# A change to a kernel

A Trainium2 kernel in raw Bass. Each change is traced through the code before it is run; then its result is given, and at the end why.

## The inputs

From the reference program:

~~~python
kernel_name = 'mk_seq_postln_d1_jaxref_r8_bf76f9'
_drawn_inputs = setup_inputs
def setup_inputs(seed: int=0):
    np.random.seed(seed)
    _w = jnp.asarray
    def _L0_attn_setup():
        import jax, jax.numpy as jnp
        import numpy as np
        DIM = 128
        HEADS = 16
        HEAD_DIM = DIM // HEADS
        FEAT = 32
        B, N = (4, 512)
        def _elu1(x):
            return jnp.where(x > 0, x + 1.0, jnp.exp(x))
        key = jax.random.key(seed)
        k_x, k_qkv, k_proj, k_wo, k_bo = jax.random.split(key, 5)
        x = jax.random.normal(k_x, (B, N, DIM), dtype=jnp.float32)
        w_qkv = jax.random.normal(k_qkv, (DIM, 3 * DIM), dtype=jnp.float32) * (1.0 / np.sqrt(DIM))
        proj_matrix = jax.random.normal(k_proj, (HEADS, HEAD_DIM, FEAT), dtype=jnp.float32) * (1.0 / np.sqrt(HEAD_DIM))
        w_out = jax.random.normal(k_wo, (DIM, DIM), dtype=jnp.float32) * (1.0 / np.sqrt(DIM))
        b_out = jax.random.normal(k_bo, (DIM,), dtype=jnp.float32) * 0.01
        return {'x': x, 'w_qkv': w_qkv, 'proj_matrix': proj_matrix, 'w_out': w_out, 'b_out': b_out}
    _L0_attn_in = _L0_attn_setup()
    def _L0_ffn_setup():
        import jax, jax.numpy as jnp
        import numpy as np
        EPS = 1e-12
        def _l2norm(v):
            n = jnp.sqrt(jnp.sum(v * v, axis=-1, keepdims=True))
            return v / jnp.maximum(n, EPS)
        key = jax.random.key(seed)
        ks = jax.random.split(key, 6)
        B, S, D, F, E = (2, 256, 128, 512, 8)
        std = 0.02
        return {'x': jax.random.normal(ks[0], (B, S, D), jnp.float32), 'Wp': jax.random.normal(ks[1], (D, D), jnp.float32) * (1.0 / np.sqrt(D)), 'sim_matrix': jax.random.normal(ks[2], (E, D), jnp.float32) * std, 'temperature': jnp.asarray(1.0, jnp.float32), 'W1': jax.random.normal(ks[3], (E, D, F), jnp.float32) * (1.0 / np.sqrt(D)), 'b1': jnp.zeros((E, F), jnp.float32), 'W2': jax.random.normal(ks[4], (E, F, D), jnp.float32) * (1.0 / np.sqrt(F)), 'b2': jnp.zeros((E, D), jnp.float32)}
    _L0_ffn_in = _L0_ffn_setup()
    _d = {'L0_attn_x': _L0_attn_in['x'], 'L0_attn_w_qkv': _L0_attn_in['w_qkv'], 'L0_attn_proj_matrix': _L0_attn_in['proj_matrix'], 'L0_attn_w_out': _L0_attn_in['w_out'], 'L0_attn_b_out': _L0_attn_in['b_out'], 'L0_ffn_Wp': _L0_ffn_in['Wp'], 'L0_ffn_sim_matrix': _L0_ffn_in['sim_matrix'], 'L0_ffn_temperature': _L0_ffn_in['temperature'], 'L0_ffn_W1': _L0_ffn_in['W1'], 'L0_ffn_b1': _L0_ffn_in['b1'], 'L0_ffn_W2': _L0_ffn_in['W2'], 'L0_ffn_b2': _L0_ffn_in['b2']}
    _x0 = _d['L0_attn_x']
    _d['L0_attn_x'] = jax.random.normal(jax.random.fold_in(jax.random.key(seed), 1), (8, 512, 128), dtype=_x0.dtype)
    del _x0
    return _d
def setup_inputs(seed=0):
    import zlib
    import numpy as np
    out = dict(_drawn_inputs(seed))
    spreads = {'L0_ffn_b1': (0.0, 0.1), 'L0_ffn_b2': (0.0, 0.1)}
    factors = {}
    for name, (base, spread) in spreads.items():
        noise = np.random.default_rng([zlib.crc32(name.encode()), seed]).standard_normal(out[name].shape)
        drawn = base * np.exp(spread * noise) if base else spread * noise
        out[name] = jnp.asarray(drawn.astype(out[name].dtype))
    for name, factor in factors.items():
        out[name] = (out[name] * factor).astype(out[name].dtype)
    return out
~~~

## The kernel

This version passes the check below. Parts that the changes do not touch are left out, as marked.

~~~python
from contextlib import ExitStack
import concourse.bass as bass
from concourse import mybir
F32 = mybir.dt.float32
F32R = mybir.dt.float32r
BF16 = mybir.dt.bfloat16
U32 = mybir.dt.uint32
I32 = mybir.dt.int32
ALU = mybir.AluOpType
ACT = mybir.ActivationFunctionType
AX = mybir.AxisListType
def build_layer(nc, x, w_qkv, proj_matrix, w_out, b_out, wp, sim, temperature, w1, b1, w2, b2, out, comb_dram):
    SEQS, N, D = x.shape
    HEADS, HD, FEAT = proj_matrix.shape
    E, _, F = w1.shape
    P = 128
    T = N // P
    NF = HEADS * FEAT
    FC = NF // P
    HC = HEADS // FC
    VW = HD + 1
    KC = HC * VW
    CH = F // P
    GW = D + E
    TOP = 8
    LN_EPS, DEN_EPS, NORM_EPS = 1e-5, 1e-8, 1e-12
    assert D == P and N == 512 and NF == 512 and F == 512
    XW = D + 4
    PAIRS = 2 * SEQS * N
    CAP = SEQS * N + P
    NT = PAIRS // P + E - 1
    EARLY = 3
    N1 = -(-(2 * N * EARLY - E * (P - 1)) // P)
    N2 = NT - N1
    SEGS = SEQS * E
    BIG = 1.0e9
    MAGIC = 12582912.0
    HALF_UP = 127.0 / 128 - 63.5 / 128
    HALF_DOWN = -63.5 / 128
    BW = F + D
    XR = 8
    YR = 4
    LOOK = 4
    def last_tile(s):
        return min(2 * N // P * (max(s, EARLY - 1) + 1) + E - 1, NT - 1)
    PE_TAIL = {0: "num_gate6", 2: "attnT", 4: "mix", 6: "rank6_x2T", 8: "gate7", 11: "rank7"}
    ACT_TAIL = {1: "squares6", 3: "attnT", 4: "tanh6", 7: "x2_high", 9: "squares7", 11: "tanh7"}
    DVE_TAIL = {1: "heads_guard6", 3: "top6", 5: "stats", 6: "rows", 7: "route6_x2_low", 9: "guard7", 10: "top7",
                12: "route7"}
    POOL_TAIL = {2: "norm6", 5: "ln1", 7: "scatter6", 10: "norm7", 12: "scatter7"}
    C_AT = {0: 38, 1: 40, 2: 42, 3: 46, 4: 54, 5: 62, 6: 70}
    with ExitStack() as ctx:
        def sb(name, shape, dt=F32):
            return ctx.enter_context(nc.sbuf_tensor(name, shape, dt))
        def sem(name):
            return ctx.enter_context(nc.semaphore(name))
        xs_dram = nc.dram_tensor("routed_rows", (E * CAP, XW), F32, kind="Internal").ap()
        y_dram = nc.dram_tensor("expert_rows", (PAIRS, D), F32, kind="Internal").ap()
        ident = sb("ident", [P, P])
        tri, ones_b = sb("tri", [P, P], BF16), sb("ones_b", [P, P], BF16)
# ... lines 61 to 64 left out
        minus_half = sb("minus_half", [P, T])
# ... lines 66 to 106 left out
        x2 = sb("x2", [P, SEQS * T, XW])
# ... lines 108 to 115 left out
        probs = sb("probs", [P, SEQS, T, 2])
# ... lines 117 to 144 left out
        pad_row = sb("pad_row", [P, E], I32)
        pad_rows = sb("pad_rows", [P, XW])
        pad_rows_i = pad_rows[:, :].bitcast(I32)
        xt = sb("xt", [P, XR, XW])
        xt_u = xt[:, :, :].rearrange("p r w -> p (r w)").bitcast(U32).rearrange("p (r w) -> p r w", w=XW)
        xtT = sb("xtT", [P, 2, P])
        h = sb("h", [P, 2, F])
        y_sb = sb("y_sb", [P, YR, D])
        yb = sb("yb", [P, 2, T, 2, D])
        z = sb("z", [P, 2, T, D])
        pre = sb("pre", [P, 2, F])
        st2, mv2 = sb("st2", [P, T, 6]), sb("mv2", [P, T, 2])
        ve2, rs2, nm2 = sb("ve2", [P, T]), sb("rs2", [P, T]), sb("nm2", [P, T])
        pair = [ctx.enter_context(nc.psum_tensor(f"pair{i}", [P, 2, N], F32)) for i in range(2)]
        B = [pair[0][:, 0, :], pair[0][:, 1, :], pair[1][:, 0, :], pair[1][:, 1, :]]
        B += [ctx.enter_context(nc.psum_tensor(f"bank{i}", [P, N], F32))[:, :] for i in range(4, 8)]
        s_in_qkv, s_in_wo, s_in_gate, s_in_bias, s_in_w2 = (
            sem("s_in_" + n) for n in ("qkv", "wo", "gate", "bias", "w2"))
        s_in_w1 = sem("s_in_w1")
        s_const = sem("s_const")
        s_dest = sem("s_dest")
        s_ones = sem("s_ones")
# ... lines 167 to 187 left out
        s_list1, s_tab1 = sem("s_list1"), sem("s_tab1")
        s_list2, s_tab2, s_pad_row = sem("s_list2"), sem("s_tab2"), sem("s_pad_row")
        s_pads = sem("s_pads")
        s_xt = [sem(f"s_xt{i}") for i in range(XR)]
        s_tT, s_tT_sb = sem("s_tT"), sem("s_tT_sb")
        s_up, s_b1, s_hT, s_gelu = sem("s_up"), sem("s_b1"), sem("s_hT"), sem("s_gelu")
        s_down, s_y = sem("s_down"), sem("s_y")
        s_ysc = [sem(f"s_ysc{i}") for i in range(YR)]
        s_yb = [sem("s_yb0"), sem("s_yb1")]
        s_z, s_ln2, s_rs2, s_nm2, s_norm = sem("s_z"), sem("s_ln2"), sem("s_rs2"), sem("s_nm2"), sem("s_norm")
        s_out = [sem("s_out0"), sem("s_out1")]
        x_view = x.rearrange("s (p t) d -> s p t d", t=T)
        out_view = out.rearrange("s (p t) d -> s p t d", t=T)
        y_view = y_dram.rearrange("(s p t k) d -> s p t k d", p=P, t=T, k=2)
        def cols(t):
            return slice(t * P, (t + 1) * P)
        def wait_if(eng, semaphore, value):
            if value > 0:
                eng.wait_ge(semaphore, value)
        def listed(i):
            return (tab1, i) if i < N1 else (tab2, i - N1)
        def wait_listed(eng, i):
            if i == 0:
                eng.wait_ge(s_tab1, 1)
            if i == N1:
                eng.wait_ge(s_tab2, 1)
        block = ctx.enter_context(nc.Block())
        @block.sync
        def _(sp):
            def load_x(s):
                wait_if(sp, s_xT, s - 1)
                wait_if(sp, s_xb, s - 1)
                sp.dma_start(x_tok[:, s % 2, :, :], x_view[s]).then_inc(s_x_in[s % 2], 16)
            def load_tile(i):
                wait_listed(sp, i)
                if i == 0:
                    sp.wait_ge(s_sc0, 64 * EARLY)
                    sp.wait_ge(s_sc1, 64 * EARLY)
                if i == N1:
                    sp.wait_ge(s_sc0, 64 * SEQS)
                    sp.wait_ge(s_sc1, 64 * SEQS)
                    sp.wait_ge(s_pads, 16 * E)
                if i >= XR:
                    sp.wait_ge(s_ysc[(i - XR) % YR], 16 * ((i - XR) // YR + 1))
                tab, j = listed(i)
                row = sp.value_load(tab[j:j + 1, 2:3], min_val=0, max_val=E * CAP - P)
                sp.dma_start(xt[:, i % XR, :], xs_dram[bass.ds(row, P), :]).then_inc(s_xt[i % XR], 16)
            def write_pads():
                sp.wait_ge(s_pad_row, 1)
                for e in range(E):
                    row = sp.value_load(pad_row[0:1, e:e + 1], min_val=0, max_val=E * CAP - P)
                    sp.dma_start(xs_dram[bass.ds(row, P), :], pad_rows[:, :]).then_inc(s_pads, 16)
            def load_y(s):
                for r in range(YR):
                    sp.wait_ge(s_ysc[r], 16 * ((last_tile(s) - r) // YR + 1))
                wait_if(sp, s_z, 3 * (s - 2) + 2)
                sp.dma_start(yb[:, s % 2, :, :, :], y_view[s]).then_inc(s_yb[s % 2], 16)
            def store(s):
                sp.wait_ge(s_norm, s + 1)
                sp.dma_start(out_view[s], z[:, s % 2, :, :]).then_inc(s_out[s % 2], 16)
            sp.dma_start(wqkv_raw[:, :], w_qkv).then_inc(s_in_qkv, 16)
            sp.dma_start(proj_raw[:, :], proj_matrix.rearrange("h i f -> (h i) f")).then_inc(s_in_qkv, 16)
            load_x(0)
            sp.dma_start(wo[:, :], w_out).then_inc(s_in_wo, 16)
            sp.dma_start(bo[:, :], b_out.partition_broadcast(P)).then_inc(s_in_wo, 16)
            sp.dma_start(wp_raw[:, :], wp).then_inc(s_in_gate, 16)
            sp.dma_start(sim_raw[:, :], sim).then_inc(s_in_gate, 16)
            sp.dma_start(sim_s[:, 0:1], temperature.partition_broadcast(E)).then_inc(s_in_gate, 16)
            load_x(1)
            sp.dma_start(w1_sb[:, :].rearrange("p (e f) -> p e f", e=E), w1.rearrange("e d f -> d e f"))\
                .then_inc(s_in_w1, 16)
            sp.dma_start(w2_sb[:, :].rearrange("p (e c d) -> p e c d", e=E, c=CH),
                         w2.rearrange("e (c p) d -> p e c d", p=P)).then_inc(s_in_w2, 16)
            sp.dma_start(bias_w[:, :, 0:F], b1.partition_broadcast(P)).then_inc(s_in_bias, 16)
            sp.dma_start(bias_w[:, :, F:BW], b2.partition_broadcast(P)).then_inc(s_in_bias, 16)
            for s in range(2, SEQS):
                load_x(s)
            for i in range(LOOK):
                load_tile(i)
            for i in range(NT + 8):
                if i + LOOK == N1:
                    write_pads()
                if i + LOOK < NT:
                    load_tile(i + LOOK)
                for s in range(SEQS - 1):
                    if i == C_AT[s] - 2:
                        load_y(s)
                    if i == C_AT[s] + 4:
                        store(s)
            load_y(SEQS - 1)
            store(SEQS - 1)
            sp.wait_ge(s_out[0], 16 * SEQS // 2)
            sp.wait_ge(s_out[1], 16 * SEQS // 2)
        @block.gpsimd
        def _(pool):
            def bias_x(s):
                pool.wait_ge(s_x_in[s % 2], 16 * (s // 2) + 16)
                wait_if(pool, s_ln1, 4 * (s - 2) + 1)
                nc.gpsimd.tensor_tensor(xb[:, s % 2, :, :], x_tok[:, s % 2, :, :],
                                        bo[:, :].unsqueeze(1).broadcast_to([P, T, D]), ALU.add).then_inc(s_xb, 1)
            def root_ln1(s):
                pool.wait_ge(s_ln1, 4 * s + 4)
                nc.gpsimd.tensor_tensor(rs1[:, :], ve1[:, :], minus_half[:, :], ALU.pow).then_inc(s_rs1, 1)
            def root_norm(s):
                pool.wait_ge(s_nc, s + 1)
                nc.gpsimd.tensor_tensor(inv_norm[:, :], norm_c[:, :], minus_half[:, :], ALU.pow).then_inc(s_in_norm, 1)
            def root_ln2(s):
                pool.wait_ge(s_ln2, 3 * s + 3)
                nc.gpsimd.tensor_tensor(rs2[:, :], ve2[:, :], minus_half[:, :], ALU.pow).then_inc(s_rs2, 1)
            def scatter_rows(s, k, semaphore):
                for t in range(T):
                    pool.indirect_dma_start(
                        out=xs_dram, out_offset=bass.IndirectOffsetOnAxis(ap=slot_of[:, s, t, k:k + 1], axis=0),
                        in_=x2[:, s * T + t, :], in_offset=None, bounds_check=E * CAP - 1, oob_is_err=False)\
                        .then_inc(semaphore, 16)
            def first_choice(s):
                pool.wait_ge(s_x2, s + 1)
                pool.wait_ge(s_slots, s + 1)
                wait_if(pool, s_sc0, 64 * s)
                scatter_rows(s, 0, s_sc0)
            def second_choice(s):
                pool.wait_ge(s_sc0, 64 * (s + 1))
                nc.gpsimd.iota(x2_i[:, s * T:(s + 1) * T, D], [[2, T]], base=2 * N * s + 1, channel_multiplier=2 * T)\
                    .then_inc(s_bump, 1)
                pool.wait_ge(s_bump, s + 1)
                wait_if(pool, s_sc1, 64 * s)
                scatter_rows(s, 1, s_sc1)
            def scatter_y(i):
                pool.wait_ge(s_y, i + 1)
                pool.indirect_dma_start(
                    out=y_dram, out_offset=bass.IndirectOffsetOnAxis(ap=xt_u[:, i % XR, D:D + 1], axis=0),
                    in_=y_sb[:, i % YR, :], in_offset=None, bounds_check=PAIRS - 1, oob_is_err=False)\
                    .then_inc(s_ysc[i % YR], 16)
            nc.gpsimd.memset(ident[:, :], 0.0).then_inc(s_const, 1)
            nc.gpsimd.memset(head_mask[:, :], 1.0).then_inc(s_const, 1)
            nc.gpsimd.memset(kv_mask[:, :], 1.0).then_inc(s_const, 1)
            nc.gpsimd.memset(minus_half[:, :], -0.5).then_inc(s_const, 1)
            nc.gpsimd.iota(iota_i[:, :, :, :], [[0, T], [0, 2], [1, E]], base=0, channel_multiplier=0)\
                .then_inc(s_const, 1)
            pool.wait_ge(s_const, 5)
            nc.gpsimd.affine_select(out=ident[:, :], in_=ident[:, :], compare_op=ALU.not_equal, fill=1.0, base=0,
                                    pattern=[[-1, P]], channel_multiplier=1).then_inc(s_const, 1)
# ... lines 330 to 332 left out
            nc.gpsimd.affine_select(out=kv_mask[:, :], in_=kv_mask[:, :], compare_op=ALU.is_ge, fill=0.0, base=0,
                                    pattern=[[-FEAT, HC]], channel_multiplier=1).then_inc(s_const, 1)
            pool.wait_ge(s_const, 9)
            nc.gpsimd.affine_select(out=head_mask[:, :], in_=head_mask[:, :], compare_op=ALU.is_ge, fill=0.0,
                                    base=HD - 1, pattern=[[HD, HEADS]], channel_multiplier=-1).then_inc(s_const, 1)
            nc.gpsimd.affine_select(out=kv_mask[:, :], in_=kv_mask[:, :], compare_op=ALU.is_ge, fill=0.0,
                                    base=FEAT - 1, pattern=[[FEAT, HC]], channel_multiplier=-1).then_inc(s_const, 1)
            pool.wait_ge(s_sim, 3)
            nc.gpsimd.tensor_tensor(sim_s[:, 2:3], sim_s[:, 1:2], minus_half[0:E, 0:1], ALU.pow).then_inc(s_sim_root, 1)
            pool.wait_ge(s_in_wo, 32)
            bias_x(0)
            nc.gpsimd.memset(x2[:, :, D + 1:XW], 0.0).then_inc(s_dest, 1)
            nc.gpsimd.iota(x2_i[:, :, D], [[2 * N, SEQS], [2, T]], base=0, channel_multiplier=2 * T)\
                .then_inc(s_dest, 1)
# ... lines 347 to 356 left out
            nc.gpsimd.tensor_copy(seg_e[:, 0:SEQS, :], iota8[:, 0:1, 0, :].broadcast_to([P, SEQS, E]))\
                .then_inc(s_dest, 1)
            nc.gpsimd.tensor_scalar(e_cap[:, :], iota8[:, 0, 0, :], float(CAP), None, ALU.mult).then_inc(s_dest, 1)
            pool.wait_ge(s_dest, 14)
            nc.gpsimd.affine_select(out=tri[:, :], in_=tri[:, :], compare_op=ALU.is_gt, fill=0.0, base=0,
                                    pattern=[[1, P]], channel_multiplier=-1).then_inc(s_dest, 1)
# ... lines 363 to 370 left out
                if q >= 0:
                    root_norm(q)
                if r >= 0:
                    root_ln1(r)
                if s + 1 < SEQS:
                    bias_x(s + 1)
                if q >= 0:
                    first_choice(q)
            second_choice(SEQS - 3)
            for i in range(NT + 8):
                at = POOL_TAIL.get(i)
                if at == "norm6":
                    root_norm(SEQS - 2)
                if at == "ln1":
                    root_ln1(SEQS - 1)
                if at == "scatter6":
                    first_choice(SEQS - 2)
                    second_choice(SEQS - 2)
                if at == "norm7":
                    root_norm(SEQS - 1)
                if at == "scatter7":
                    first_choice(SEQS - 1)
                    second_choice(SEQS - 1)
                if 0 <= i - 3 < NT:
                    scatter_y(i - 3)
                for s in range(SEQS - 1):
                    if i == C_AT[s] + 1:
                        root_ln2(s)
            root_ln2(SEQS - 1)
        @block.tensor
        def _(pe):
            def three(dst, w_hi, w_lo, m_hi, m_lo, start=True, stop=True):
                nc.tensor.matmul(dst, w_hi, m_hi, start=start, stop=False)
                nc.tensor.matmul(dst, w_hi, m_lo, start=False, stop=False)
                return nc.tensor.matmul(dst, w_lo, m_hi, start=False, stop=stop)
            def transpose_x(s):
                pe.wait_ge(s_x_in[s % 2], 16 * (s // 2) + 16)
                wait_if(pe, s_v_ext, s)
                for t in range(T):
                    mm = nc.tensor.transpose(B[4][:, cols(t)], x_tok[:, s % 2, t, :], ident[:, :])
                mm.then_inc(s_xT, 1)
            def values(s):
                pe.wait_ge(s_xT_lo, s + 1)
                for t in range(T):
                    mm = three(B[4][:, cols(t)], xT_hi[:, cols(t)], xT_lo[:, cols(t)], wv_hi[:, :], wv_lo[:, :])
                mm.then_inc(s_v, 1)
            def keys(s, i):
                if i == 0:
                    wait_if(pe, s_feat, 4 * s)
                else:
                    wait_if(pe, s_attn, s)
                for j in range(2):
                    t = cols(2 * i + j)
                    mm = three(pair[1 - i][:, j, :], xT_hi[:, t], xT_lo[:, t], wk_hi[:, :], wk_lo[:, :])
                mm.then_inc(s_pre, 1)
            def queries(s, i):
                pe.wait_ge(s_relu, 4 * s + i + 1)
                for j in range(2):
                    c = cols(2 * i + j)
                    mm = three(pair[1 - i][:, j, :], wq_hi[:, c], wq_lo[:, c], xT_hi[:, :], xT_lo[:, :])
                mm.then_inc(s_pre, 1)
            def sum_keys_values(s):
                pe.wait_ge(s_feat, 4 * s + 2)
                pe.wait_ge(s_v_ext, s + 1)
                wait_if(pe, s_pos, 4 * (s - 2) + 2)
                for c in range(FC):
                    for t in range(T):
                        mm = nc.tensor.matmul(B[5][:, c * KC:(c + 1) * KC], k_feat[:, t, cols(c)],
                                              v_ext[:, t, c * HC:(c + 1) * HC, :], start=(t == 0), stop=(t == T - 1))
                mm.then_inc(s_kv, 1)
            def numerators(s):
                pe.wait_ge(s_feat, 4 * s + 4)
                pe.wait_ge(s_kv_bd, s + 1)
                for t in range(T):
                    for c in range(FC):
                        at = (t % 2 * FC + c) * KC
                        mm = nc.tensor.matmul(B[t // 2][:, at:at + KC], q_feat[:, c, cols(t)],
                                              kv_bd[:, c, :, :], start=True, stop=True)
                mm.then_inc(s_num, 1)
            def transpose_attn(s):
                pe.wait_ge(s_attn, s + 1)
                for t in range(T):
                    mm = nc.tensor.transpose(B[6][:, cols(t)], attn[:, t, :, :].rearrange("p h i -> p (h i)"),
                                             ident[:, :])
                mm.then_inc(s_aT, 1)
            def mix_heads(s):
                pe.wait_ge(s_attnT, s + 1)
                wait_if(pe, s_scores, s)
                for t in range(T):
                    mm = nc.tensor.matmul(B[7][:, cols(t)], attnT[:, cols(t)], wo[:, :], start=True, stop=True)
                mm.then_inc(s_mix, 1)
            def transpose_x2(s):
                pe.wait_ge(s_x2, s + 1)
                for t in range(T):
                    mm = nc.tensor.transpose(B[6][:, cols(t)], x2[:, s * T + t, 0:D], ident[:, :])
                mm.then_inc(s_x2T, 1)
            def gate(s):
                pe.wait_ge(s_x2T_lo, s + 1)
                for t in range(T):
                    at = t % 2 * GW
                    mm = three(B[7 if t < 2 else 5][:, at:at + GW], x2T_hi[:, cols(t)], x2T_lo[:, cols(t)],
                               gate_hi[:, :], gate_lo[:, :])
                mm.then_inc(s_gate, 1)
            def rank(s):
                pe.wait_ge(s_member, s + 1)
                pe.wait_ge(s_dest, 15)
                W = (T + 1) * E
                nc.tensor.matmul(B[5][:, 0:W], tri[:, :], member[:, :, :].rearrange("p t e -> p (t e)"),
                                 start=True, stop=False)
                for t in range(T):
                    mm = nc.tensor.matmul(B[5][:, (t + 1) * E:W], ones_b[:, :],
                                          member[:, t:t + 1, :].broadcast_to([P, T - t, E]),
                                          start=False, stop=(t == T - 1))
                mm.then_inc(s_rank, 1)
            def keep_warm(n, bank):
                for _ in range(n):
                    nc.tensor.transpose(bank[:, 0:P], ident[:, :], ident[:, :])
# ... lines 488 to 536 left out
            def transpose_tile(i):
                pe.wait_ge(s_xt[i % XR], 16 * (i // XR) + 16)
                wait_if(pe, s_tT_sb, i)
                nc.tensor.transpose(B[4][:, 0:P], xt[:, i % XR, 0:D], ident[:, :]).then_inc(s_tT, 1)
# ... lines 541 to 552 left out
            def transpose_h(i):
                pe.wait_ge(s_b1, i + 1)
                wait_if(pe, s_gelu, i)
                for c in range(CH):
                    mm = nc.tensor.transpose(B[3][:, cols(c)], pre[:, i % 2, cols(c)], ident[:, :])
                mm.then_inc(s_hT, 1)
# ... lines 559 to 596 left out
        def _(act):
            def load_table(function):
                nc.scalar.activation(table_probe[:, :], minus_half[:, 0:1], function)
            def x_high(s):
                act.wait_ge(s_xT, s + 1)
                wait_if(act, s_pre, 4 * s)
                nc.scalar.activation(xT_hi[:, :], B[4], ACT.Copy).then_inc(s_xT_hi, 1)
            def exps(s, i):
                act.wait_ge(s_pre, 4 * s + i + 1)
                wait_if(act, s_feat, 4 * s + i - 1)
                src = pair[1 - i % 2][:, :, :].rearrange("p j n -> p (j n)")
                nc.scalar.activation(expo[:, i % 2, :], src, ACT.Exp)
                nc.scalar.activation(relu[:, i % 2, :], src, ACT.Relu).then_inc(s_relu, 1)
            def attention_T(s):
                act.wait_ge(s_aT, s + 1)
                wait_if(act, s_mix, s)
                nc.scalar.activation(attnT[:, :], B[6], ACT.Copy).then_inc(s_attnT, 1)
            def x2_high(s):
                act.wait_ge(s_x2T, s + 1)
                wait_if(act, s_gate, s)
                nc.scalar.activation(x2T_hi[:, :], B[6], ACT.Copy).then_inc(s_x2T_hi, 1)
            def square_norms(s):
                act.wait_ge(s_gate, s + 1)
                wait_if(act, s_nc, s)
                for t in range(T):
                    at = t % 2 * GW
                    ins = nc.scalar.activation(squares[:, t, :], B[7 if t < 2 else 5][:, at:at + D], ACT.Square,
                                               accum_out=norm_sq[:, t:t + 1])
                ins.then_inc(s_sq, 1)
            def gap_to_tanh(s):
                act.wait_ge(s_gap, s + 1)
                nc.scalar.activation(gap_tanh[:, :], gap[:, :], ACT.Tanh, scale=0.5).then_inc(s_tanh, 1)
            act.wait_ge(s_const, 11)
            load_table(ACT.Exp)
            act.wait_ge(s_wqkT_ps, 1)
            nc.scalar.activation(wqkT[:, :, :].rearrange("p i d -> p (i d)"), B[6][:, 0:2 * P], ACT.Copy)\
                .then_inc(s_wqkT, 1)
            nc.scalar.activation(wv_hi[:, :], wqkv_raw[:, 2 * D:3 * D], ACT.Copy).then_inc(s_fold_hi, 1)
            x_high(0)
            act.wait_ge(s_fold, 1)
            nc.scalar.activation(wk_hi[:, :], B[7], ACT.Copy).then_inc(s_fold_hi, 1)
            act.wait_ge(s_fold, 2)
            nc.scalar.activation(wq_hi[:, :], B[5], ACT.Copy).then_inc(s_fold_hi, 1)
            exps(0, 0)
            exps(0, 1)
            act.wait_ge(s_cols_ps, 1)
            nc.scalar.activation(simT[:, :], B[6][:, P:P + E], ACT.Copy).then_inc(s_cols, 1)
            nc.scalar.activation(gate_hi[:, 0:D], B[6][:, 0:D], ACT.Copy).then_inc(s_gw_hi, 1)
            exps(0, 2)
            exps(0, 3)
            act.wait_ge(s_gfold, 1)
            nc.scalar.activation(gate_hi[:, D:GW], B[7][:, 0:E], ACT.Copy).then_inc(s_gw_hi, 1)
            for s in range(1, SEQS):
# ... lines 650 to 663 left out
            x2_high(SEQS - 2)
            def take_tile(i):
                act.wait_ge(s_tT, i + 1)
                wait_if(act, s_up, i - 1)
                nc.scalar.activation(xtT[:, i % 2, :], B[4][:, 0:P], ACT.Copy).then_inc(s_tT_sb, 1)
            def gelu(i):
                act.wait_ge(s_hT, i + 1)
                wait_if(act, s_down, i - 1)
                nc.scalar.activation(h[:, i % 2, :], B[3], ACT.Gelu).then_inc(s_gelu, 1)
            def last_rows(s):
                act.wait_ge(s_nm2, s + 1)
                for t in range(T):
                    ins = nc.scalar.activation(z[:, s % 2, t, :], z[:, s % 2, t, :], ACT.Identity,
                                               scale=rs2[:, t:t + 1], bias=nm2[:, t:t + 1])
                ins.then_inc(s_norm, 1)
            for i in range(NT + 8):
                at = ACT_TAIL.get(i)
                if at == "squares6":
                    square_norms(SEQS - 2)
                if at == "attnT":
                    attention_T(SEQS - 1)
                if at == "tanh6":
                    gap_to_tanh(SEQS - 2)
                if at == "x2_high":
                    x2_high(SEQS - 1)
                if at == "squares7":
                    square_norms(SEQS - 1)
                if at == "tanh7":
                    gap_to_tanh(SEQS - 1)
                if i < NT:
                    take_tile(i)
                if 0 <= i - 2 < NT:
                    gelu(i - 2)
                for s in range(SEQS - 1):
                    if i == C_AT[s] + 2:
                        last_rows(s)
            last_rows(SEQS - 1)
        @block.vector
        def _(dve):
            def x_low(s):
                dve.wait_ge(s_xT_hi, s + 1)
                nc.vector.tensor_tensor(xT_lo[:, :], B[4], xT_hi[:, :].bitcast(F32), ALU.subtract).then_inc(s_xT_lo, 1)
            def take_values(s):
                dve.wait_ge(s_ones, 1)
                dve.wait_ge(s_v, s + 1)
                wait_if(dve, s_kv, s)
                nc.vector.tensor_copy(v_ext[:, :, :, 0:HD].rearrange("p t h i -> p (t h) i"),
                                      B[4].rearrange("p (g i) -> p g i", i=HD)).then_inc(s_v_ext, 1)
            def features(s, i):
# ... lines 713 to 719 left out
                nc.vector.scalar_tensor_tensor(
                    out=dst.rearrange("p j n -> p (j n)"), in0=expo[:, i % 2, :], scalar=1.0, in1=relu[:, i % 2, :],
                    op0=ALU.min, op1=ALU.add).then_inc(s_feat, 1)
            def mask_key_values(s):
                dve.wait_ge(s_kv, s + 1)
                wait_if(dve, s_num, s)
                nc.vector.tensor_tensor(kv_bd[:, :, :, :],
                                        B[5][:, 0:FC * KC].rearrange("p (c j i) -> p c j i", c=FC, j=HC),
                                        kv_mask[:, :].unsqueeze(1).unsqueeze(3).broadcast_to([P, FC, HC, VW]),
                                        ALU.mult).then_inc(s_kv_bd, 1)
            def normalize_heads(s):
                dve.wait_ge(s_num, s + 1)
                G = 2 * HEADS
                views = [B[i][:, 0:G * VW].rearrange("p (g i) -> p g i", i=VW) for i in range(2)]
                flat = den[:, :, :].rearrange("p t h -> p (t h)")
                for i, v in enumerate(views):
                    nc.vector.tensor_scalar(flat[:, i * G:(i + 1) * G], v[:, :, HD], DEN_EPS, None, ALU.add)\
                        .then_inc(s_den, 1)
                dve.wait_ge(s_den, 3 * s + 2)
                nc.vector.reciprocal(inv_den[:, :, :].rearrange("p t h -> p (t h)"), flat).then_inc(s_den, 1)
                dve.wait_ge(s_den, 3 * s + 3)
                wait_if(dve, s_aT, s)
                for i, v in enumerate(views):
                    ins = nc.vector.tensor_tensor(
                        attn[:, 2 * i:2 * i + 2, :, :].rearrange("p t h i -> p (t h) i"), v[:, :, 0:HD],
                        inv_den[:, 2 * i:2 * i + 2, :].rearrange("p t h -> p (t h)").unsqueeze(2)
                        .broadcast_to([P, G, HD]), ALU.mult)
                ins.then_inc(s_attn, 1)
            def row_statistics(rows, stats, moments, biased, semaphore, base):
                for t in range(T):
                    ins = nc.vector.bn_stats(stats[:, t, :], rows(t))
                ins.then_inc(semaphore, 1)
                dve.wait_ge(semaphore, base + 1)
                for t in range(T):
                    ins = nc.vector.bn_aggr(moments[:, t, :], stats[:, t, :])
                ins.then_inc(semaphore, 1)
                dve.wait_ge(semaphore, base + 2)
                nc.vector.tensor_scalar(biased[:, :], moments[:, :, 1], LN_EPS, None, ALU.add).then_inc(semaphore, 1)
            def sum_and_statistics(s):
                dve.wait_ge(s_mix, s + 1)
                dve.wait_ge(s_xb, s + 1)
                nc.vector.tensor_tensor(s1[:, :, :].rearrange("p t d -> p (t d)"), B[7],
                                        xb[:, s % 2, :, :].rearrange("p t d -> p (t d)"), ALU.add).then_inc(s_ln1, 1)
                dve.wait_ge(s_ln1, 4 * s + 1)
                row_statistics(lambda t: s1[:, t, :], st1, mv1, ve1, s_ln1, 4 * s + 1)
            def norm_rows(s):
                dve.wait_ge(s_rs1, s + 1)
                for t in range(T):
                    ins = nc.vector.tensor_scalar(x2[:, s * T + t, 0:D], s1[:, t, :], mv1[:, t, 0:1], rs1[:, t:t + 1],
                                                  ALU.subtract, ALU.mult)
                ins.then_inc(s_x2, 1)
            def x2_low(s):
                dve.wait_ge(s_x2T_hi, s + 1)
                nc.vector.tensor_tensor(x2T_lo[:, :], B[6], x2T_hi[:, :].bitcast(F32), ALU.subtract)\
                    .then_inc(s_x2T_lo, 1)
            def guard_norms(s):
                dve.wait_ge(s_sq, s + 1)
                nc.vector.tensor_scalar(norm_c[:, :], norm_sq[:, :], NORM_EPS ** 2, None, ALU.max).then_inc(s_nc, 1)
            def top_two(s):
                dve.wait_ge(s_in_norm, s + 1)
                for i in range(2):
                    ins = nc.vector.tensor_tensor(
                        scores[:, 2 * i:2 * i + 2, :],
                        B[7 if i == 0 else 5][:, 0:2 * GW].rearrange("p (t g) -> p t g", g=GW)[:, :, D:GW],
                        inv_norm[:, 2 * i:2 * i + 2].unsqueeze(2).broadcast_to([P, 2, E]), ALU.mult)
                ins.then_inc(s_scores, 1)
                dve.wait_ge(s_scores, s + 1)
                for t in range(T):
                    ins = nc.vector.max(best[:, t, :], scores[:, t, :])
                ins.then_inc(s_best, 1)
                dve.wait_ge(s_best, s + 1)
                nc.vector.tensor_tensor(gap[:, :], best[:, :, 0], best[:, :, 1], ALU.subtract).then_inc(s_gap, 1)
                for t in range(T):
                    ins = nc.vector.max_index(best_i[:, t, :], best[:, t, :], scores[:, t, :])
                ins.then_inc(s_route, 1)
                dve.wait_ge(s_route, 2 * s + 1)
                nc.vector.tensor_tensor(chosen[:, :, :, :], iota8[:, :, :, :],
# ... lines 797 to 801 left out
            def weigh(s):
                dve.wait_ge(s_tanh, s + 1)
                nc.vector.tensor_scalar(probs[:, s, :, 0], gap_tanh[:, :], 0.5, 0.5, ALU.mult, ALU.add)
                nc.vector.tensor_scalar(probs[:, s, :, 1], gap_tanh[:, :], -0.5, 0.5, ALU.mult, ALU.add)
# ... lines 806 to 855 left out
            def second_list():
# ... lines 857 to 876 left out
                dve.wait_ge(s_list2, 6)
                nc.vector.tensor_scalar(ge2[:, :], c2[:, :], part_f[:, 0:1], None, ALU.is_le).then_inc(s_list2, 1)
                nc.vector.tensor_tensor(rel2[:, :], first[:, 0:SEQS, :].rearrange("p s e -> p (s e)"), c2[:, 0:SEGS],
                                        ALU.subtract).then_inc(s_list2, 1)
# ... lines 881 to 896 left out
                dve.wait_ge(s_list2, 13)
                nc.vector.tensor_reduce(sum2[:, :], val2[:, :, :], AX.X, ALU.add).then_inc(s_list2, 1)
                dve.wait_ge(s_list2, 14)
                nc.vector.tensor_scalar(tab2[:, 0:1], sum2[:, 0:1], float(F), None, ALU.mult).then_inc(s_list2, 1)
                nc.vector.tensor_scalar(tab2[:, 1:2], sum2[:, 0:1], float(BW), None, ALU.mult).then_inc(s_list2, 1)
                nc.vector.scalar_tensor_tensor(out=tab2[:, 2:3], in0=part_f[:, :], scalar=float(P), in1=sum2[:, 1:2],
                                               op0=ALU.mult, op1=ALU.add).then_inc(s_list2, 1)
                dve.wait_ge(s_list2, 17)
                nc.vector.tensor_copy(tab2[:, 3:4], part_f[:, :]).then_inc(s_tab2, 1)
# ... lines 906 to 917 left out
            dve.wait_ge(s_sim, 1)
            nc.vector.tensor_reduce(sim_s[:, 3:4], sim_sq[:, :], AX.X, ALU.add).then_inc(s_sim, 1)
            dve.wait_ge(s_sim, 2)
            nc.vector.tensor_scalar(sim_s[:, 1:2], sim_s[:, 3:4], NORM_EPS ** 2, None, ALU.max).then_inc(s_sim, 1)
            nc.vector.reciprocal(inv_temp[:, :], sim_s[:, 0:1]).then_inc(s_sim, 1)
            dve.wait_ge(s_fold_hi, 2)
# ... lines 924 to 976 left out
                    .then_inc(s_b1, 1)
            def take_y(i):
                dve.wait_ge(s_down, i + 1)
                if i >= YR:
                    dve.wait_ge(s_ysc[i % YR], 16 * (i // YR))
                flat = bias_w[:, :, :].rearrange("p e f -> p (e f)")[:, F:]
                nc.vector.tensor_tensor(y_sb[:, i % YR, :], B[0][:, 0:D], flat[:, bass.ds(shift[i], D)], ALU.add)\
                    .then_inc(s_y, 1)
                del shift[i]
            def blend(s):
                dve.wait_ge(s_yb[s % 2], 16 * (s // 2) + 16)
                if s >= 2:
                    dve.wait_ge(s_out[s % 2], 16 * (s // 2))
                for t in range(T):
                    ins = nc.vector.scalar_tensor_tensor(
                        out=z[:, s % 2, t, :], in0=yb[:, s % 2, t, 0, :], scalar=probs[:, s, t, 0:1],
                        in1=x2[:, s * T + t, 0:D], op0=ALU.mult, op1=ALU.add)
                ins.then_inc(s_z, 1)
                dve.wait_ge(s_z, 3 * s + 1)
                for t in range(T):
                    ins = nc.vector.scalar_tensor_tensor(
                        out=z[:, s % 2, t, :], in0=yb[:, s % 2, t, 1, :], scalar=probs[:, s, t, 1:2],
                        in1=z[:, s % 2, t, :], op0=ALU.mult, op1=ALU.add)
                ins.then_inc(s_z, 1)
                dve.wait_ge(s_z, 3 * s + 2)
                wait_if(dve, s_norm, s)
                row_statistics(lambda t: z[:, s % 2, t, :], st2, mv2, ve2, s_ln2, 3 * s)
                dve.wait_ge(s_ln2, 3 * s + 3)
                nc.vector.tensor_scalar(nm2[:, :], mv2[:, :, 0], -1.0, None, ALU.mult).then_inc(s_z, 1)
            def shift_rows(s):
                dve.wait_ge(s_rs2, s + 1)
                dve.wait_ge(s_z, 3 * s + 3)
                nc.vector.tensor_tensor(nm2[:, :], nm2[:, :], rs2[:, :], ALU.mult).then_inc(s_nm2, 1)
            for i in range(NT + 8):
                at = DVE_TAIL.get(i)
                if at == "heads_guard6":
                    normalize_heads(SEQS - 1)
                    guard_norms(SEQS - 2)
                if at == "top6":
                    top_two(SEQS - 2)
                if at == "stats":
                    sum_and_statistics(SEQS - 1)
                if at == "rows":
# ... lines 1020 to 1028 left out
                if at == "route7":
                    weigh(SEQS - 1)
                    place(SEQS - 1)
                    second_list()
                if 0 <= i - 1 < NT:
                    add_b1(i - 1)
                if 0 <= i - 3 < NT:
                    take_y(i - 3)
                for s in range(SEQS - 1):
                    if i == C_AT[s]:
                        blend(s)
                    if i == C_AT[s] + 2:
                        shift_rows(s)
            blend(SEQS - 1)
            shift_rows(SEQS - 1)
_INS = ["L0_attn_x", "L0_attn_w_qkv", "L0_attn_proj_matrix", "L0_attn_w_out", "L0_attn_b_out", "L0_ffn_Wp",
        "L0_ffn_sim_matrix", "L0_ffn_temperature", "L0_ffn_W1", "L0_ffn_b1", "L0_ffn_W2", "L0_ffn_b2"]
def kernel(**inputs):
    import numpy as _np
    import concourse.bacc as _bacc
    from concourse import mybir as _mybir
    from concourse.bass_utils import run_bass_kernel_spmd as _run
    nc = _bacc.Bacc("TRN2", target_bir_lowering=False, num_devices=1)
    arrays, args = {}, []
    for name in _INS:
        a = _np.ascontiguousarray(inputs[name])
        if a.ndim == 0:
            a = a.reshape(1)
        arrays[f"in_{name}_dram"] = a
        args.append(nc.dram_tensor(f"in_{name}_dram", a.shape, _mybir.dt.from_np(a.dtype), kind="ExternalInput").ap())
    shape = inputs["L0_attn_x"].shape
    out = nc.dram_tensor("out_0_dram", shape, _mybir.dt.float32, kind="ExternalOutput").ap()
    scratch = nc.dram_tensor("comb_scratch", (inputs["L0_ffn_sim_matrix"].shape[0], shape[1]), _mybir.dt.float32,
                             kind="Internal").ap()
    build_layer(nc, *args, out, scratch)
    r = _run(nc, [arrays], core_ids=[0])
    return r.results[0]["out_0_dram"]
~~~

## The check

Each version is built for the chip and then run in the instruction-level simulator with its race detector on. The run must end, and the outputs must be finite and agree with the reference within bounds. A version can fail by a data race, a semaphore race, a deadlock, NaN or inf, wrong values, a read of memory that it has not written, or a refusal by the build. The simulator fills memory that was never written with NaN and refuses most reads of bytes that still belong to an earlier tile.

## Change 1, to the kernel above

~~~diff
--- before.py
+++ after.py
@@ -29,7 +29,7 @@
     PAIRS = 2 * SEQS * N
     CAP = SEQS * N + P
     NT = PAIRS // P + E - 1
-    EARLY = 3
+    EARLY = 4
     N1 = -(-(2 * N * EARLY - E * (P - 1)) // P)
     N2 = NT - N1
     SEGS = SEQS * E
@@ -47,8 +47,9 @@
     ACT_TAIL = {1: "squares6", 3: "attnT", 4: "tanh6", 7: "x2_high", 9: "squares7", 11: "tanh7"}
     DVE_TAIL = {1: "heads_guard6", 3: "top6", 5: "stats", 6: "rows", 7: "route6_x2_low", 9: "guard7", 10: "top7",
                 12: "route7"}
-    POOL_TAIL = {2: "norm6", 5: "ln1", 7: "scatter6", 10: "norm7", 12: "scatter7"}
-    C_AT = {0: 38, 1: 40, 2: 42, 3: 46, 4: 54, 5: 62, 6: 70}
+    POOL_TAIL = {2: "norm6", 5: "ln1", 7: "first6", 10: "norm7", 11: "second6", 13: "first7", 15: "second7"}
+    C_AT = {0: 46, 1: 50, 2: 54, 3: 58, 4: 62, 5: 66, 6: 70}
+    C_AGGR, C_SHIFT, C_ROWS, C_STORE = 6, 8, 9, 12
     with ExitStack() as ctx:
         def sb(name, shape, dt=F32):
             return ctx.enter_context(nc.sbuf_tensor(name, shape, dt))
@@ -194,7 +195,8 @@
         s_down, s_y = sem("s_down"), sem("s_y")
         s_ysc = [sem(f"s_ysc{i}") for i in range(YR)]
         s_yb = [sem("s_yb0"), sem("s_yb1")]
-        s_z, s_ln2, s_rs2, s_nm2, s_norm = sem("s_z"), sem("s_ln2"), sem("s_rs2"), sem("s_nm2"), sem("s_norm")
+        s_z0, s_z, s_st2 = sem("s_z0"), sem("s_z"), sem("s_st2")
+        s_ln2, s_rs2, s_nm2, s_norm = sem("s_ln2"), sem("s_rs2"), sem("s_nm2"), sem("s_norm")
         s_out = [sem("s_out0"), sem("s_out1")]
         x_view = x.rearrange("s (p t) d -> s p t d", t=T)
         out_view = out.rearrange("s (p t) d -> s p t d", t=T)
@@ -240,10 +242,10 @@
             def load_y(s):
                 for r in range(YR):
                     sp.wait_ge(s_ysc[r], 16 * ((last_tile(s) - r) // YR + 1))
-                wait_if(sp, s_z, 3 * (s - 2) + 2)
+                wait_if(sp, s_z, T * (s - 1))
                 sp.dma_start(yb[:, s % 2, :, :, :], y_view[s]).then_inc(s_yb[s % 2], 16)
             def store(s):
-                sp.wait_ge(s_norm, s + 1)
+                sp.wait_ge(s_norm, 2 * s + 2)
                 sp.dma_start(out_view[s], z[:, s % 2, :, :]).then_inc(s_out[s % 2], 16)
             sp.dma_start(wqkv_raw[:, :], w_qkv).then_inc(s_in_qkv, 16)
             sp.dma_start(proj_raw[:, :], proj_matrix.rearrange("h i f -> (h i) f")).then_inc(s_in_qkv, 16)
@@ -264,15 +266,15 @@
                 load_x(s)
             for i in range(LOOK):
                 load_tile(i)
-            for i in range(NT + 8):
+            for i in range(NT + 13):
                 if i + LOOK == N1:
                     write_pads()
                 if i + LOOK < NT:
                     load_tile(i + LOOK)
                 for s in range(SEQS - 1):
-                    if i == C_AT[s] - 2:
+                    if i == C_AT[s] - 3:
                         load_y(s)
-                    if i == C_AT[s] + 4:
+                    if i == C_AT[s] + C_STORE:
                         store(s)
             load_y(SEQS - 1)
             store(SEQS - 1)
@@ -292,7 +294,7 @@
                 pool.wait_ge(s_nc, s + 1)
                 nc.gpsimd.tensor_tensor(inv_norm[:, :], norm_c[:, :], minus_half[:, :], ALU.pow).then_inc(s_in_norm, 1)
             def root_ln2(s):
-                pool.wait_ge(s_ln2, 3 * s + 3)
+                pool.wait_ge(s_ln2, 2 * s + 2)
                 nc.gpsimd.tensor_tensor(rs2[:, :], ve2[:, :], minus_half[:, :], ALU.pow).then_inc(s_rs2, 1)
             def scatter_rows(s, k, semaphore):
                 for t in range(T):
@@ -377,24 +379,26 @@
                 if q >= 0:
                     first_choice(q)
             second_choice(SEQS - 3)
-            for i in range(NT + 8):
+            for i in range(NT + 13):
                 at = POOL_TAIL.get(i)
                 if at == "norm6":
                     root_norm(SEQS - 2)
                 if at == "ln1":
                     root_ln1(SEQS - 1)
-                if at == "scatter6":
+                if at == "first6":
                     first_choice(SEQS - 2)
-                    second_choice(SEQS - 2)
                 if at == "norm7":
                     root_norm(SEQS - 1)
-                if at == "scatter7":
+                if at == "second6":
+                    second_choice(SEQS - 2)
+                if at == "first7":
                     first_choice(SEQS - 1)
+                if at == "second7":
                     second_choice(SEQS - 1)
                 if 0 <= i - 3 < NT:
                     scatter_y(i - 3)
                 for s in range(SEQS - 1):
-                    if i == C_AT[s] + 1:
+                    if i == C_AT[s] + C_AGGR:
                         root_ln2(s)
             root_ln2(SEQS - 1)
         @block.tensor
@@ -670,13 +674,14 @@
                 act.wait_ge(s_hT, i + 1)
                 wait_if(act, s_down, i - 1)
                 nc.scalar.activation(h[:, i % 2, :], B[3], ACT.Gelu).then_inc(s_gelu, 1)
-            def last_rows(s):
-                act.wait_ge(s_nm2, s + 1)
-                for t in range(T):
+            def last_rows(s, i):
+                if i == 0:
+                    act.wait_ge(s_nm2, s + 1)
+                for t in (2 * i, 2 * i + 1):
                     ins = nc.scalar.activation(z[:, s % 2, t, :], z[:, s % 2, t, :], ACT.Identity,
                                                scale=rs2[:, t:t + 1], bias=nm2[:, t:t + 1])
                 ins.then_inc(s_norm, 1)
-            for i in range(NT + 8):
+            for i in range(NT + 13):
                 at = ACT_TAIL.get(i)
                 if at == "squares6":
                     square_norms(SEQS - 2)
@@ -695,9 +700,10 @@
                 if 0 <= i - 2 < NT:
                     gelu(i - 2)
                 for s in range(SEQS - 1):
-                    if i == C_AT[s] + 2:
-                        last_rows(s)
-            last_rows(SEQS - 1)
+                    if C_ROWS <= i - C_AT[s] < C_ROWS + 2:
+                        last_rows(s, i - C_AT[s] - C_ROWS)
+            for i in range(2):
+                last_rows(SEQS - 1, i)
         @block.vector
         def _(dve):
             def x_low(s):
@@ -983,31 +989,46 @@
                 nc.vector.tensor_tensor(y_sb[:, i % YR, :], B[0][:, 0:D], flat[:, bass.ds(shift[i], D)], ALU.add)\
                     .then_inc(s_y, 1)
                 del shift[i]
-            def blend(s):
-                dve.wait_ge(s_yb[s % 2], 16 * (s // 2) + 16)
-                if s >= 2:
-                    dve.wait_ge(s_out[s % 2], 16 * (s // 2))
-                for t in range(T):
-                    ins = nc.vector.scalar_tensor_tensor(
-                        out=z[:, s % 2, t, :], in0=yb[:, s % 2, t, 0, :], scalar=probs[:, s, t, 0:1],
-                        in1=x2[:, s * T + t, 0:D], op0=ALU.mult, op1=ALU.add)
-                ins.then_inc(s_z, 1)
-                dve.wait_ge(s_z, 3 * s + 1)
-                for t in range(T):
-                    ins = nc.vector.scalar_tensor_tensor(
-                        out=z[:, s % 2, t, :], in0=yb[:, s % 2, t, 1, :], scalar=probs[:, s, t, 1:2],
-                        in1=z[:, s % 2, t, :], op0=ALU.mult, op1=ALU.add)
-                ins.then_inc(s_z, 1)
-                dve.wait_ge(s_z, 3 * s + 2)
-                wait_if(dve, s_norm, s)
-                row_statistics(lambda t: z[:, s % 2, t, :], st2, mv2, ve2, s_ln2, 3 * s)
-                dve.wait_ge(s_ln2, 3 * s + 3)
-                nc.vector.tensor_scalar(nm2[:, :], mv2[:, :, 0], -1.0, None, ALU.mult).then_inc(s_z, 1)
+            def weigh_first(s, t):
+                if t == 0:
+                    dve.wait_ge(s_yb[s % 2], 16 * (s // 2) + 16)
+                    if s >= 2:
+                        dve.wait_ge(s_out[s % 2], 16 * (s // 2))
+                nc.vector.scalar_tensor_tensor(
+                    out=z[:, s % 2, t, :], in0=yb[:, s % 2, t, 0, :], scalar=probs[:, s, t, 0:1],
+                    in1=x2[:, s * T + t, 0:D], op0=ALU.mult, op1=ALU.add).then_inc(s_z0, 1)
+            def weigh_second(s, t):
+                dve.wait_ge(s_z0, T * s + t + 1)
+                nc.vector.scalar_tensor_tensor(
+                    out=z[:, s % 2, t, :], in0=yb[:, s % 2, t, 1, :], scalar=probs[:, s, t, 1:2],
+                    in1=z[:, s % 2, t, :], op0=ALU.mult, op1=ALU.add).then_inc(s_z, 1)
+            def last_stats(s, t):
+                dve.wait_ge(s_z, T * s + t + 1)
+                nc.vector.bn_stats(st2[:, t, :], z[:, s % 2, t, :]).then_inc(s_st2, 1)
+            def last_moments(s):
+                dve.wait_ge(s_st2, T * s + T)
+                wait_if(dve, s_norm, 2 * s)
+                for t in range(T):
+                    ins = nc.vector.bn_aggr(mv2[:, t, :], st2[:, t, :])
+                ins.then_inc(s_ln2, 1)
+                dve.wait_ge(s_ln2, 2 * s + 1)
+                nc.vector.tensor_scalar(ve2[:, :], mv2[:, :, 1], LN_EPS, None, ALU.add).then_inc(s_ln2, 1)
             def shift_rows(s):
                 dve.wait_ge(s_rs2, s + 1)
-                dve.wait_ge(s_z, 3 * s + 3)
-                nc.vector.tensor_tensor(nm2[:, :], nm2[:, :], rs2[:, :], ALU.mult).then_inc(s_nm2, 1)
-            for i in range(NT + 8):
+                nc.vector.scalar_tensor_tensor(out=nm2[:, :], in0=mv2[:, :, 0], scalar=-1.0, in1=rs2[:, :],
+                                               op0=ALU.mult, op1=ALU.mult).then_inc(s_nm2, 1)
+            def blend(s, k):
+                if 0 <= k < T:
+                    weigh_first(s, k)
+                if 0 <= k - 1 < T:
+                    weigh_second(s, k - 1)
+                if 0 <= k - 2 < T:
+                    last_stats(s, k - 2)
+                if k == C_AGGR:
+                    last_moments(s)
+                if k == C_SHIFT:
+                    shift_rows(s)
+            for i in range(NT + 13):
                 at = DVE_TAIL.get(i)
                 if at == "heads_guard6":
                     normalize_heads(SEQS - 1)
@@ -1035,12 +1056,9 @@
                 if 0 <= i - 3 < NT:
                     take_y(i - 3)
                 for s in range(SEQS - 1):
-                    if i == C_AT[s]:
-                        blend(s)
-                    if i == C_AT[s] + 2:
-                        shift_rows(s)
-            blend(SEQS - 1)
-            shift_rows(SEQS - 1)
+                    blend(s, i - C_AT[s])
+            for k in range(C_SHIFT + 1):
+                blend(SEQS - 1, k)
 _INS = ["L0_attn_x", "L0_attn_w_qkv", "L0_attn_proj_matrix", "L0_attn_w_out", "L0_attn_b_out", "L0_ffn_Wp",
         "L0_ffn_sim_matrix", "L0_ffn_temperature", "L0_ffn_W1", "L0_ffn_b1", "L0_ffn_W2", "L0_ffn_b2"]
 def kernel(**inputs):
~~~

### Trace

1. The diff, in order.
   - `EARLY` goes 3 to 4, which moves `N1`, `N2`, `last_tile` and the `s_sc0`/`s_sc1` waits of tile 0.
   - `POOL_TAIL` splits each late scatter into first and second choice.
   - `C_AT` becomes 46, 50, 54, 58, 62, 66, 70, with `C_AGGR` 6, `C_SHIFT` 8, `C_ROWS` 9 and `C_STORE` 12.
   - New semaphores are `s_z0` and `s_st2`; `s_z`, `s_ln2` and `s_norm` are recounted.
   - SP: `load_y` runs at `C_AT - 3` and waits `T * (s - 1)`. `store` runs at `C_AT + 12` and waits `2 * s + 2`.
   - Pool: `root_ln2` waits `2 * s + 2`, at `C_AT + 6`.
   - ACT: `last_rows` is two halves at +9 and +10.
   - DVE: `blend(s, k)` spreads its work over k = 0..8, touching `z`, `yb`, `st2`, `mv2`, `ve2`, `nm2`. The loops run to `NT + 13`.

2. Constants. `PAIRS` = 8192 and `NT` = 64 + 7 = 71. `N1` = ceil((4096 - 1016) / 128) = ceil(24.06) = 25, and `N2` = 46. `last_tile` gives 39 for s = 0..3, then 47, 55, 63, 70. Loops run i = 0..83, and the last in-loop store is 70 + 12 = 82, inside the range. The bodies of `first_list` and `place` are left out, so their use of `EARLY` is not judged.

3. Is every y row present for `load_y`? `load_y(0)` is at SP i = 43, after `load_tile(47)`, and needs tiles through 39. `load_tile(47)` itself needs the scatter of tile 39. No cycle there. `load_y(4)` at i = 59 needs tile 47, and `load_y(6)` at i = 67 needs tile 63, the tile that `load_tile(70)` waited for at i = 66 being 62. DVE takes tile 63 in iteration 66, so that wait alone is not blocking.

4. Recounted `s_z`. Slot `yb[s % 2]` is free once all second blends of s - 2 are done, which is `T * (s - 1)` increments: 4 for s = 2, 24 for s = 7. `weigh_second` gives four per sequence, in sequence order, because (s, 3) falls at C + 4 and (s + 1, 0) at C + 5. The counts agree.

5. Could `st2` be overwritten early? `last_stats(s + 1, 0)` is at C + 6, the same iteration as `last_moments(s)`. The s loop calls `blend(s, 6)` first, and `last_moments` ends behind `dve.wait_ge(s_ln2, 2 * s + 1)`, so the `bn_aggr` instructions have completed before `st2[:, 0]` is rewritten. `mv2` is next rewritten at C + 10, after `shift_rows(s)` at C + 8 in program order. The next `last_moments` waits `s_norm` at 2(s + 1), which ACT reaches only after `s_nm2` of s. That also covers `rs2` and `nm2`.

6. `shift_rows` dropped the `s_z` wait. It now reads `mv2` and `rs2`, and `s_rs2` follows `s_ln2` at 2s + 2, behind the `bn_aggr` increment. The `mv2` read is ordered. Its three operands are SBUF tiles starting at partition 0, so no quadrant issue arises.

7. Scatter split. `second_choice(6)` at i = 11 still waits `s_sc0` at 448 before its iota rewrites column D; `first_choice(7)` follows at 13. SP wants all scatters at `load_tile(25)`, at SP i = 21. Pool reaches 15 with only `scatter_y(11)` behind it, and DVE runs `second_list` at 12. Tiles through 24 come from the first list, so this does not lock.

8. Slot `z[s % 2]`. `weigh_first(s, 0)` contains `dve.wait_ge(s_out[s % 2], 16 * (s // 2))`. For s = 2 that is `s_out[0]` >= 16, the store of sequence 0. DVE meets it in iteration `C_AT[2]` = 54. SP issues `store(0)` in iteration 46 + 12 = 58. Can SP get from 54 to 58 while DVE stands in 54?

9. What DVE has delivered by then. In iteration 54, before the blends, it runs `add_b1(53)` and `take_y(51)`. `blend(0, 8)` and `blend(1, 4)` come before `blend(2, 0)`, so `s_nm2` reaches 1. Tile 52's `take_y` belongs to DVE iteration 55, unreached.

10. SP's side. At i = 55, `load_tile(59)` waits for the scatter of tile 51, which can finish. `load_y(3)` there waits for tiles through 39 and `s_z` >= 8. Sequence 0 gave 4; sequence 1 gives its fourth at k = 4, which is DVE i = 54, issued by `blend(1, 4)` before the stall. This passes. At i = 56, `load_tile(60)` runs `sp.wait_ge(s_ysc[0], 16 * 14)`, that is, tiles 0, 4, ..., 52. `scatter_y(52)` waits `s_y` >= 53, but `s_y` stops at 52. SP stops at i = 56, two iterations short of `store(0)`.

11. Is there another path to `s_out[0]`? Only `store` increments it, and SP executes its stream in order. The old spacing is consistent: `blend(2)` and `store(0)` were both at 42, where `load_tile(46)` needed tile 38 and DVE had already taken 39.

12. ACT closes a second cycle. `store(0)` needs `s_norm` >= 2, and the second half of `last_rows(0)` is at ACT i = 56, after `gelu(54)`. That needs `s_hT` >= 55, for which `transpose_h(54)` waits `s_b1` >= 55. `add_b1(54)` is in DVE iteration 55. The body of `add_b1` is partly left out, but its `s_b1` increment is printed. So even an SP that ran ahead would find `s_norm` at 1.

13. Could something fail earlier? The `z` read-modify-write is guarded by `s_z0`, the statistics by `s_z`, and ACT's in-place write by `s_nm2`, which comes after all four statistics. The new counters each have one producing engine. No unordered access showed in the printed lines before iteration 54.

14. Weighing. The stall depends on program positions, not on timing: DVE at 54 waits for a store at SP 58, SP at 56 waits for tile 52, and tile 52 waits for DVE 55. It is met on every schedule. The forecast is a deadlock among DVE, SP and Pool, with ACT and PE stalled behind them.

Verdict before the run: it deadlocks (chance of passing: 3 in 100).

### Result

The version deadlocked.

~~~text
DeadlockException: Deadlock detected!
simulate(): machine quiescent with 6 timeline(s) still parked — deadlock:
  Core 0: DVE waits for SP, SP waits for PL, PL waits for DVE.
  Core 0: DVE is stuck at I-9437 (TensorScalarPtr, kernel.py:997): s_out0 (Sem198) is 0 and must be >= 16. SP I-1163 (DMACopy, kernel.py:249) would add 16, but comes 15 instructions after I-1119, where SP is stuck; 3 more instructions would add to it.
  Core 0: SP is stuck at I-1119 (TensorLoad, kernel.py:235): s_ysc0 (Sem185) is 208 and must be >= 224. PL I-1876 (DMACopy, kernel.py:319) would add 16, but comes 1 instruction after I-1875, where PL is stuck; 4 more instructions would add to it.
  Core 0: PL is stuck at I-1875 (RegisterMove, just before kernel.py:319): s_y (Sem184) is 52 and must be >= 53. DVE I-9456 (TensorTensor, kernel.py:989) would add 1, but comes 9 instructions after I-9437, where DVE is stuck; 18 more instructions would add to it.
  Core 0: ACT is stuck at I-7178 (EventSemaphore, just before kernel.py:676): s_hT (Sem181) is 54 and must be >= 55. PE I-5723 (Matmult, kernel.py:561) would add 1, but comes 4 instructions after I-5719, where PE is stuck; 16 more instructions would add to it.
  Core 0: PE is stuck at I-5719 (EventSemaphore, just before kernel.py:561): s_b1 (Sem180) is 54 and must be >= 55. DVE I-9449 (TensorTensor, kernel.py:982) would add 1, but comes 6 instructions after I-9437, where DVE is stuck; 16 more instructions would add to it.
~~~

## Trying a fix

Steps 8 to 12 found it: I-9437 is `weigh_first(2, 0)` wanting `s_out0` >= 16, SP I-1119 wants `s_ysc0` >= 224, and Pool wants `s_y` >= 53. Two `z` slots recur after 8 iterations, but `C_STORE` is 12. A third slot recurs after 12 and keeps the spread.

~~~diff
--- before.py
+++ after.py
@@ -51,4 +51,5 @@
     C_AT = {0: 46, 1: 50, 2: 54, 3: 58, 4: 62, 5: 66, 6: 70}
     C_AGGR, C_SHIFT, C_ROWS, C_STORE = 6, 8, 9, 12
+    ZR = 3
     with ExitStack() as ctx:
         def sb(name, shape, dt=F32):
@@ -153,5 +154,5 @@
         y_sb = sb("y_sb", [P, YR, D])
         yb = sb("yb", [P, 2, T, 2, D])
-        z = sb("z", [P, 2, T, D])
+        z = sb("z", [P, ZR, T, D])
         pre = sb("pre", [P, 2, F])
         st2, mv2 = sb("st2", [P, T, 6]), sb("mv2", [P, T, 2])
@@ -198,5 +199,5 @@
         s_z0, s_z, s_st2 = sem("s_z0"), sem("s_z"), sem("s_st2")
         s_ln2, s_rs2, s_nm2, s_norm = sem("s_ln2"), sem("s_rs2"), sem("s_nm2"), sem("s_norm")
-        s_out = [sem("s_out0"), sem("s_out1")]
+        s_out = [sem(f"s_out{i}") for i in range(ZR)]
         x_view = x.rearrange("s (p t) d -> s p t d", t=T)
         out_view = out.rearrange("s (p t) d -> s p t d", t=T)
@@ -247,5 +248,5 @@
             def store(s):
                 sp.wait_ge(s_norm, 2 * s + 2)
-                sp.dma_start(out_view[s], z[:, s % 2, :, :]).then_inc(s_out[s % 2], 16)
+                sp.dma_start(out_view[s], z[:, s % ZR, :, :]).then_inc(s_out[s % ZR], 16)
             sp.dma_start(wqkv_raw[:, :], w_qkv).then_inc(s_in_qkv, 16)
             sp.dma_start(proj_raw[:, :], proj_matrix.rearrange("h i f -> (h i) f")).then_inc(s_in_qkv, 16)
@@ -279,6 +280,6 @@
             load_y(SEQS - 1)
             store(SEQS - 1)
-            sp.wait_ge(s_out[0], 16 * SEQS // 2)
-            sp.wait_ge(s_out[1], 16 * SEQS // 2)
+            for r in range(ZR):
+                sp.wait_ge(s_out[r], 16 * ((SEQS - 1 - r) // ZR + 1))
         @block.gpsimd
         def _(pool):
@@ -679,5 +680,5 @@
                     act.wait_ge(s_nm2, s + 1)
                 for t in (2 * i, 2 * i + 1):
-                    ins = nc.scalar.activation(z[:, s % 2, t, :], z[:, s % 2, t, :], ACT.Identity,
+                    ins = nc.scalar.activation(z[:, s % ZR, t, :], z[:, s % ZR, t, :], ACT.Identity,
                                                scale=rs2[:, t:t + 1], bias=nm2[:, t:t + 1])
                 ins.then_inc(s_norm, 1)
@@ -993,17 +994,17 @@
                 if t == 0:
                     dve.wait_ge(s_yb[s % 2], 16 * (s // 2) + 16)
-                    if s >= 2:
-                        dve.wait_ge(s_out[s % 2], 16 * (s // 2))
+                    if s >= ZR:
+                        dve.wait_ge(s_out[s % ZR], 16 * (s // ZR))
                 nc.vector.scalar_tensor_tensor(
-                    out=z[:, s % 2, t, :], in0=yb[:, s % 2, t, 0, :], scalar=probs[:, s, t, 0:1],
+                    out=z[:, s % ZR, t, :], in0=yb[:, s % 2, t, 0, :], scalar=probs[:, s, t, 0:1],
                     in1=x2[:, s * T + t, 0:D], op0=ALU.mult, op1=ALU.add).then_inc(s_z0, 1)
             def weigh_second(s, t):
                 dve.wait_ge(s_z0, T * s + t + 1)
                 nc.vector.scalar_tensor_tensor(
-                    out=z[:, s % 2, t, :], in0=yb[:, s % 2, t, 1, :], scalar=probs[:, s, t, 1:2],
-                    in1=z[:, s % 2, t, :], op0=ALU.mult, op1=ALU.add).then_inc(s_z, 1)
+                    out=z[:, s % ZR, t, :], in0=yb[:, s % 2, t, 1, :], scalar=probs[:, s, t, 1:2],
+                    in1=z[:, s % ZR, t, :], op0=ALU.mult, op1=ALU.add).then_inc(s_z, 1)
             def last_stats(s, t):
                 dve.wait_ge(s_z, T * s + t + 1)
-                nc.vector.bn_stats(st2[:, t, :], z[:, s % 2, t, :]).then_inc(s_st2, 1)
+                nc.vector.bn_stats(st2[:, t, :], z[:, s % ZR, t, :]).then_inc(s_st2, 1)
             def last_moments(s):
                 dve.wait_ge(s_st2, T * s + T)
~~~

DVE first waits on `s_out[0]` at 58 for `store(0)` at SP 58. Before that store, SP needs tile 54, taken in DVE iteration 57, and ACT's rows at 56, which need `add_b1(54)` from DVE 55. The same distances, or longer ones, hold for later sequences. The final counts become 48, 48 and 32. The slot adds 2 KiB per partition and one semaphore; the space total rests on left-out allocations, and is the main risk beside a hidden later fault. Chance of passing: 88 in 100.

The patched version passed the check.

The patched version passed, so the run bears out that the third slot breaks the cycle and that the larger `z` fits; it was not run on a chip. The patch cures the fault: the release of `z` now comes within reach of its reuse, and the spread `blend` and the new `C_AT` stay. It gives up 2 KiB per partition and one semaphore, and no overlap. No hunk was tested alone. The distances in the try also rest on the order of the tensor engine's loop, which is left out; that this order serves them is shown by the passing run alone.

## Why change 1 failed

The rule comes from the code: each engine runs its own stream in order, so a slot's reuse may wait only for a release that the other engines can reach on work issued before that wait. Before the change the old `C_AT` with a store at +4 kept this: no store that a blend waited for came in a later iteration than the blend. A chip would hang as well (not run).

The trace in hindsight. The forecast was right, and by the real cause. Steps 8 to 10 decided it, and the message confirms them. The waits of ACT and PE in step 12 are confirmed too; that step used the printed `s_b1` increment of the partly left-out `add_b1`, and the message bears it out. The value of `s_norm` is not in the message and rests on the code. The recounts of `N1` = 25, `last_tile`, the `s_z` thresholds and the old spacing at 42 all hold. The result shows that the early-list and scatter waits of step 7 did not lock. Step 13's finding on unordered accesses is supported up to the stall by the failing run. The patched version ran to the end and passed with one set of `st2`, `mv2`, `ve2`, `rs2` and `nm2`, which agrees with steps 5 and 6.

To carry over. When a software pipeline is rescheduled by iteration numbers, compare the iteration where a buffer slot is reused with the one where its release is issued, and check whether the releasing engine can get there on the work finished before the reuse wait.
